# A change to a kernel

A Trainium2 kernel in raw Bass. Each change is traced through the code before it is run; then its result is given, and at the end why.

## The inputs

From the reference program:

~~~python
kernel_name = 'mk_rec_standalone_d1_rec_r8_0d486d'
~~~

The reference program's inputs, by name, type and shape:

~~~text
r_cont_features: float32 [1024, 20]
r_item_id: int32 [1024]
r_past_interactions: int32 [1024, 10]
r_price_rank: int32 [1024]
r_city: int32 [1024]
r_last_item: int32 [1024]
r_impression_index: int32 [1024]
r_past_interactions_sess: int32 [1024, 30]
r_past_actions_sess: int32 [1024, 30]
r_last_click_item: int32 [1024]
r_last_click_impression: int32 [1024]
r_last_interact_index: int32 [1024]
r_neighbor_prices: float32 [1024, 25]
r_city_platform: int32 [1024]
L0_rec_mask: bool [1024, 10]
L0_rec_emb_item: float32 [62500, 128]
L0_rec_emb_price: float32 [30, 128]
L0_rec_emb_city: float32 [6250, 128]
L0_rec_emb_imp: float32 [30, 128]
L0_rec_emb_act: float32 [10, 128]
L0_rec_emb_cp: float32 [7500, 128]
L0_rec_gru_wih0: float32 [2, 192, 256]
L0_rec_gru_whh0: float32 [2, 192, 64]
L0_rec_gru_bih0: float32 [2, 192]
L0_rec_gru_bhh0: float32 [2, 192]
L0_rec_gru_wih1: float32 [2, 192, 128]
L0_rec_gru_whh1: float32 [2, 192, 64]
L0_rec_gru_bih1: float32 [2, 192]
L0_rec_gru_bhh1: float32 [2, 192]
L0_rec_bn_g: float32 [1920]
L0_rec_bn_b: float32 [1920]
L0_rec_w1: float32 [1852, 1920]
L0_rec_b1: float32 [1852]
L0_rec_w2: float32 [256, 1920]
L0_rec_b2: float32 [256]
L0_rec_wout: float32 [256]
L0_rec_bout: float32 []
~~~

## The kernel

This version passes the check below. Parts that the changes do not touch are left out, as marked.

~~~python
from contextlib import ExitStack
import concourse.bass as bass
from concourse import mybir
ALU = mybir.AluOpType
ACT = mybir.ActivationFunctionType
F32 = mybir.dt.float32
F32R = mybir.dt.float32r
BF16 = mybir.dt.bfloat16
I32 = mybir.dt.int32
U32 = mybir.dt.uint32
P = 128
H = 64
T = 30
B = 1024
BT = B // P
C = 2
CW = B // C
PAIRS = T // 2
PEEL = 3
OWN = PAIRS - PEEL
NPAST = 10
FT = 15
MT = 15
H1 = 1852
N2 = 256
EPS = 1e-5
V_ITEM, V_CITY, V_CP, V_PRICE, V_IMP, V_ACT = 62500, 6250, 7500, 30, 30, 10
SMALL = T + 4
G_ITEM, G_LAST, G_LCI, G_CITY, G_CP, G_POOL = range(6)
(X_ITEM, X_POOL, X_PRICE, X_CITY, X_LAST, X_IMP, X_INTER, X_ILAST, X_SESS, X_LCI, X_LCIMP, X_LII, X_ILC,
 X_IMPL, X_CP) = range(15)
R_CONT, R_NEIGH, R_CONT2, R_SUM2, R_SQ, R_SECOND = 0, 20, 64, 96, 97, 98
N_CONT, N_NEIGH = 20, 25
def rec_kernel(nc, d, out):
    xT_dram = nc.dram_tensor("session_x_T", (T, P, B), F32, kind="Internal").ap()
    h0_dram = nc.dram_tensor("layer0_h_T", (T, P, B), F32, kind="Internal").ap()
    small_dram = nc.dram_tensor("small_ids", (SMALL, B), BF16, kind="Internal").ap()
    ctx = ExitStack()
    with ctx:
        def sb(name, shape, dt=F32):
            return ctx.enter_context(nc.sbuf_tensor(name, shape, dt))
        def sem(name):
            return ctx.enter_context(nc.semaphore(name))
        ident = sb("ident", [P, P])
        ones = sb("ones", [P, 1])
        cmp_act = sb("cmp_act", [2 * 32, 1])
        cmp_emb = sb("cmp_emb", [90, 1])
        small_lim = sb("small_lim", [SMALL, 2])
        wx = [sb(f"wx{l}", [P, 2, 3, H]) for l in range(2)]
        wa = sb("wa", [P, 2, 3, H])
# ... lines 51 to 55 left out
        act_T = sb("act_T", [P, V_ACT])
        act_tab = sb("act_tab", [64, 3, 2 * H], BF16)
        emb_s = sb("emb_s", [30, 2, P])
        emb_tab = sb("emb_tab", [90, 2, P], BF16)
        bn1 = sb("bn1", [P, 2, FT])
        bn2 = sb("bn2", [P, 2, MT + 1])
        b1 = sb("b1", [P, MT])
# ... lines 63 to 66 left out
        NCOL = T + NPAST + 5
# ... lines 68 to 70 left out
        other = sb("other", [P, B])
        mv1 = sb("mv1", [P, FT, 2])
        st = sb("st", [P, FT, 2, 6])
        std = sb("std", [P, FT])
        ac = sb("ac", [P, 2, FT])
# ... lines 76 to 79 left out
        w2r = sb("w2r", [P, 3, N2])
        w1r = sb("w1r", [P, 2, FT, P])
        with nc.sbuf_tensor("XH", [P, FT, B], F32) as XH:
            pass
        x_lo = sb("x_lo", [P, FT, B], F32R)
        with ExitStack() as gru:
            def gb(name, shape, dt=F32):
                return gru.enter_context(nc.sbuf_tensor(name, shape, dt))
# ... lines 88 to 93 left out
            act_rows = gb("act_rows", [64, 2, B], BF16)
            E = gb("E", [P, 6, BT, P])
            work = gb("work", [P, 14 * B])
        x_hi = sb("x_hi", [P, FT, B], F32R)
        h1 = sb("h1", [P, 2, B])
        w_hi = sb("w_hi", [P, 2, FT, P], F32R)
        w_lo = sb("w_lo", [P, 2, FT, P], F32R)
        r, z, n, zc = (XH[:, k, :].rearrange("p (c b) -> p c b", c=C) for k in (9, 10, 11, 14))
        xs = work[:, 0:4 * B].rearrange("p (par f b) -> p par f b", par=2, f=2)
        xe = work[:, 4 * B:8 * B].rearrange("p (par f b) -> p par f b", par=2, f=2)
# ... lines 104 to 112 left out
        part = XH[0:V_ACT, 5, 0:3 * 6 * H // 2].bitcast(BF16).rearrange("p (k n) -> p k n", k=3)
        emb_rest = XH[0:30, 9, 0:2 * 2 * P].rearrange("p (k e n) -> p k e n", k=2, e=2)
        emb_part = XH[0:30, 10, 0:3 * P].bitcast(BF16).rearrange("p (k e n) -> p k e n", k=3, e=2)
        feat_rows = XH[0:90, 6:8, :].rearrange("p a b -> p (a b)").bitcast(BF16).rearrange("p (k b) -> p k b", k=4)
        feat_oh = XH[0:90, 12:14, :].rearrange("p a b -> p (a b)").bitcast(BF16).rearrange("p (k b) -> p k b", k=4)
        sq = work[:, 0:B]
        srow = work[0:1, B:4 * B].rearrange("p (k b) -> p k b", k=3)
        s_sb = work[0:1, 4 * B:5 * B]
        h2 = h1
        y = other[0:1, :]
        ps = ctx.enter_context(nc.psum_tensor("ps", [P, 8, CW], F32))
        ps_r, ps_z, ps_xn = ps[:, 0:2, :], ps[:, 2:4, :], ps[:, 4:6, :]
        ps_t = ps[:, 7, :]
        def ps_hn(c, own):
            return ps[:, 6 + c * own, :]
# ... lines 128 to 132 left out
        s_parts = sem("act_table_parts_placed")
# ... lines 134 to 155 left out
        s_frow = sem("feature_rows_loaded")
        s_foh = sem("feature_onehots")
        s_fx = sem("feature_vector_ops")
        s_sq = sem("feature_square")
# ... lines 160 to 162 left out
        s_oth2 = sem("other_sums_placed")
        s_c2 = sem("cont_squared")
        s_sqrt = sem("deviation")
        s_app = sem("features_normalised")
        s_w1 = [sem(f"w1_loaded{i}") for i in range(2)]
        s_hi, s_lo = sem("w1_high_part"), sem("w1_low_part")
        s_xhi = sem("x_high_part")
        s_m1 = sem("dense1_product")
        s_m1e = sem("dense1_relu")
        s_bn = sem("second_norm_step")
        s_dev = sem("second_deviation")
        s_norm = sem("tile_normalised")
        s_w2 = [sem(f"w2_loaded{i}") for i in range(3)]
        s_m2 = sem("dense2_product")
# ... lines 177 to 179 left out
        s_out = sem("output_stored")
        s_tick_pool, s_tick_sp = sem("tick_pool"), sem("tick_sp")
        s_tick_act, s_tick_dve = sem("tick_act"), sem("tick_dve")
        N_W = 19
        L1N = 2 * T
        def col(j):
            return ids_ok[:, j * BT:(j + 1) * BT]
        block = ctx.enter_context(nc.Block())
        @block.sync
        def _(sp):
# ... lines 190 to 192 left out
            for dst, src in ((ident[:], d["ident"]), (cmp_act[:], d["cmp_act"]), (cmp_emb[:], d["cmp_emb"]),
                             (wx[0][:], d["wih0"][0:P]), (wa[:], d["wih0"][P:2 * P]), (wx[1][:], d["wih1"]),
                             (bih[:], d["bih"]), (bhh[:], d["bhh"]), (act_T[:], d["act_T"]),
                             (emb_s[:, 0, :], d["emb_price"]), (emb_s[:, 1, :], d["emb_imp"]),
                             (bn1[:], d["bn1"]), (bn2[:], d["bn2"]), (b1[:], d["b1"]), (b2[:], d["b2"])):
                sp.dma_start(dst, src).then_inc(s_pre_w, 16)
            sp.wait_ge(s_dve, 1)
            for l in range(2):
# ... lines 201 to 205 left out
            for k in range(3):
                for f in range(2):
                    sp.dma_start(act_tab[32 * f + 10 * k:32 * f + 10 * k + 10, :, f * H:(f + 1) * H],
                                 part[:, k, :].rearrange("p (f g n) -> p f g n", f=2, g=3)[:, f]).then_inc(s_parts, 16)
                sp.dma_start(emb_tab[30 * k:30 * k + 30, :, :], emb_part[:, k, :, :]).then_inc(s_parts, 16)
            def load_x(S, par):
                sp.dma_start(xs[:, par, 0, :], xT_dram[S]).then_inc(s_xs[par], 16)
                sp.dma_start(xs[:, par, 1, :], xT_dram[T - 1 - S]).then_inc(s_xs[par], 16)
            def load_actions(S, par):
                sp.dma_start(act_rows[0:32, par, :], small_dram[S].partition_broadcast(32)).then_inc(s_ar[par], 16)
                sp.dma_start(act_rows[32:64, par, :], small_dram[T - 1 - S].partition_broadcast(32)).then_inc(s_ar[par], 16)
            def load1(S, par):
                sp.dma_start(xs[:, par, 0, :], h0_dram[S]).then_inc(s_xs[par], 16)
                sp.dma_start(xs[:, par, 1, :], h0_dram[T - 1 - S]).then_inc(s_xs[par], 16)
            def store_h(S):
                for c in range(C):
                    sp.wait_ge(s_h, 2 * S + c + 3)
                    sp.dma_start(h0_dram[S, 0:H, c * CW:(c + 1) * CW], h[0:H, c, :]).then_inc(s_hs[c], 16)
                    sp.dma_start(h0_dram[T - 1 - S, H:P, c * CW:(c + 1) * CW], h[H:P, c, :]).then_inc(s_hs[c], 16)
# ... lines 225 to 228 left out
            with sp.Fori(0, (T // 2 - PEEL) // 2) as i:
                for u in range(2):
                    S = i * 2 + u
# ... lines 232 to 240 left out
            with sp.Fori((T // 2 - PEEL) // 2, T // 2 - 1) as i:
                for u in range(2):
                    S = i * 2 + u
# ... lines 244 to 259 left out
            with sp.Fori(0, T // 2 - 1) as i:
                for u in range(2):
                    S = i * 2 + u
                    sp.wait_ge(s_px, S * 2 + 2 + L1N)
                    load1(S + 1, (u + 1) % 2)
            sp.wait_ge(s_px, 2 * (T - 2) + 2 + L1N)
            load1(T - 1, 1)
            for k in range(4):
                sp.dma_start(feat_rows[:, k, :], small_dram[T + k].partition_broadcast(90)).then_inc(s_frow, 16)
            sp.wait_ge(s_c2, 1)
            sp.dma_start(other[R_CONT:R_CONT + N_CONT, :], d["cont_T"]).then_inc(s_oth, 16)
            sp.dma_start(other[R_NEIGH:R_NEIGH + N_NEIGH, :], d["neigh_T"]).then_inc(s_oth, 16)
# ... lines 272 to 281 left out
            with sp.Fori(0, MT // 2) as i:
                for u in range(2):
                    m = i * 2 + u
                    sp.wait_ge(s_lo, m + 1)
                    sp.dma_start(w1r[:, u], d["w1"][m + 2]).then_inc(s_w1[u], 16)
                    sp.wait_ge(s_m2, m + 2)
                    sp.dma_start(w2r[:, u], d["w2"][:, m + 2]).then_inc(s_w2[u], 16)
            sp.wait_ge(s_w2[1], 16 * (MT // 2 + 1))
            sp.wait_ge(s_ye, 1)
# ... lines 291 to 293 left out
        def _(pool):
            pool.wait_ge(s_idok, 3)
            def gather(dst, idx, table, done):
                pool.indirect_dma_start(dst, None, table,
                                        bass.IndirectOffsetOnAxis(ap=idx.bitcast(U32), axis=0)).then_inc(done, 16)
            def gather_pair(j, par, first=False):
                nc.gpsimd.tensor_copy(ids_now[:, par, :], ids_ok[:, bass.ds(j * (2 * BT), 2 * BT)]).then_inc(s_now, 1)
                pool.wait_ge(s_now, j + 1)
                pool.sem_inc(s_tick_pool, 1)
                for f in range(2):
                    for b in range(BT):
                        gather(ring[:, par, f, b, :], ids_now[:, par, f * BT + b:f * BT + b + 1], d["emb_item"],
                               s_gath[par])
            gather_pair(0, 0)
            gather_pair(1, 1)
            with pool.Fori(1, PAIRS // 2) as i:
                for u in range(2):
                    j = i * 2 + u
                    pool.wait_ge(s_t, (j - 1) * 4)
                    gather_pair(j, u)
            pool.wait_ge(s_t, (PAIRS - 2) * 4)
            gather_pair(PAIRS - 1, 0)
            for b in range(BT):
                gather(E[:, G_POOL, b, :], col(T)[:, b:b + 1], d["emb_item"], s_fring)
            pool.wait_ge(s_t, PAIRS * 4)
            with pool.Fori(1, NPAST) as k:
                pool.wait_ge(s_fpool, k)
                nc.gpsimd.tensor_copy(ids_now[:, 1, 0:BT], ids_ok[:, bass.ds((k + T) * BT, BT)]).then_inc(s_fnow, 1)
                pool.wait_ge(s_fnow, k)
                pool.sem_inc(s_tick_pool, 1)
                for b in range(BT):
                    gather(ring[:, 1, 0, b, :], ids_now[:, 1, b:b + 1], d["emb_item"], s_fring)
            at = T + NPAST
            for slot, table in ((G_ITEM, "emb_item"), (G_LAST, "emb_item"), (G_LCI, "emb_item"),
                                (G_CITY, "emb_city"), (G_CP, "emb_cp")):
                for b in range(BT):
                    gather(E[:, slot, b, :], col(at + slot)[:, b:b + 1], d[table], s_fgath)
        @block.tensor
        def _(pe):
            pe.wait_ge(s_pre_w, 16 * N_W)
            pe.wait_ge(s_dve, 5)
            nc.tensor.matmul(ps_hn(0, 0)[0:V_ACT, 0:384], act_T[:], wa[:].rearrange("p f g n -> p (f g n)"),
                             start=True, stop=True).then_inc(s_tabps, 1)
            def transpose_quarter(q, par, w_gath, w_ev):
                if q == 0:
                    pe.wait_ge(s_gath[par], w_gath)
                pe.wait_ge(s_ev, w_ev)
                f, half = q // 2, q % 2
                for k in range(4):
                    last = nc.tensor.transpose(ps_t[:, k * P:(k + 1) * P], ring[:, par, f, 4 * half + k, :], ident[:])
                last.then_inc(s_t, 1)
# ... lines 345 to 359 left out
                def part(w, rhs, g, bank, start=False, stop=False):
                    return nc.tensor.matmul(bank, w[:, l, g, :], rhs[:, c, :], start=start, stop=stop,
                                            skip_group_check=True)
# ... lines 363 to 380 left out
            with pe.Fori(0, (T // 2 - PEEL) // 2) as i:
                for u in range(2):
                    S = i * 2 + u
# ... lines 384 to 397 left out
            with pe.Fori((T // 2 - PEEL) // 2, T // 2) as i:
                for u in range(2):
                    S = i * 2 + u
# ... lines 401 to 405 left out
            with pe.Fori(T // 2, T) as i:
                for u in range(2):
                    S = i * 2 + u
# ... lines 409 to 428 left out
                                                start=True, stop=True)
                last.then_inc(s_ft, 1)
            pe.wait_ge(s_fe, 10)
            for k in range(6):
                for half in range(2):
                    last = nc.tensor.matmul(ps[0:1, half, :], ones[:], XH[:, k, half * CW:(half + 1) * CW],
                                            start=(k == 0), stop=(k == 5))
            for k in range(6):
                pe.wait_ge(s_sq, k + 1)
                for half in range(2):
                    last = nc.tensor.matmul(ps[0:1, 2 + half, :], ones[:], sq[:, half * CW:(half + 1) * CW],
                                            start=(k == 0), stop=(k == 5))
                last.then_inc(s_sqp, 1)
            def dense1(m, par, w_m1e):
                pe.wait_ge(s_lo, m + 1)
                pe.wait_ge(s_m1e, w_m1e)
                for half in range(2):
                    bank = ps[:, 4 + 2 * par + half, :]
                    cols = slice(half * CW, (half + 1) * CW)
                    for k in range(FT):
                        if isinstance(m, int) and m == 0 and half == 0:
                            pe.wait_ge(s_app, k + 1)
                        nc.tensor.matmul(bank, w_lo[:, par, k, :], x_hi[:, k, cols], start=(k == 0), stop=False)
                        nc.tensor.matmul(bank, w_hi[:, par, k, :], x_lo[:, k, cols], start=False, stop=False)
                        last = nc.tensor.matmul(bank, w_hi[:, par, k, :], x_hi[:, k, cols], start=False,
                                                stop=(k == FT - 1))
                    last.then_inc(s_m1, 1)
            def dense2(w_norm, slot, w_w2, rhs, start=False, stop=False):
                pe.wait_ge(s_norm, w_norm)
                pe.wait_ge(s_w2[slot], w_w2)
                for m2 in range(2):
                    for half in range(2):
                        last = nc.tensor.matmul(ps[:, 2 * m2 + half, :], w2r[:, slot, m2 * P:(m2 + 1) * P],
                                                rhs[:, half * CW:(half + 1) * CW], start=start, stop=stop,
                                                skip_group_check=True)
                last.then_inc(s_m2, 1)
            dense1(0, 0, 2)
            dense2(1, 2, 16, other, start=True)
            with pe.Fori(0, MT // 2) as i:
                for u in range(2):
                    m = i * 2 + u
                    dense1(m + 1, 1 - u, m * 2 + 2)
                    dense2(m + 2, u, (i + 1) * 16, h1[:, u, :])
            dense2(MT + 1, 0, 16 * (MT // 2 + 1), h1[:, 0, :], stop=True)
            pe.wait_ge(s_m2e, 4)
            for half in range(2):
                for m in range(2):
# ... lines 476 to 479 left out
        def _(act):
            act.wait_ge(s_pre_w, 16 * N_W)
            act.wait_ge(s_dve, 5)
            def evacuate(j, q, par):
                act.wait_ge(s_t, j * 4 + q + 1)
                nc.scalar.activation(xe[:, par, q // 2, (q % 2) * CW:(q % 2 + 1) * CW], ps_t, ACT.Copy).then_inc(s_ev, 1)
            def store_pair(j, par):
                act.wait_ge(s_ev, j * 4 + 5)
                act.dma_start(xT_dram[j], xe[:, par, 0, :]).then_inc(s_xd[par], 16)
                act.dma_start(xT_dram[T - 1 - j], xe[:, par, 1, :]).then_inc(s_xd[par], 16)
            def gates(l, c, N):
                act.wait_ge(s_pr, N + 1)
                nc.scalar.activation(r[:, c, :], ps_r[:, c, :], ACT.Sigmoid, bias=brz[:, l, 0:1]).then_inc(s_r, 1)
                act.wait_ge(s_pz, N + 1)
                nc.scalar.activation(z[:, c, :], ps_z[:, c, :], ACT.Sigmoid, bias=brz[:, l, 1:2]).then_inc(s_z, 1)
                nc.scalar.activation(zc[:, c, :], ps_z[:, c, :], ACT.Sigmoid, bias=brz_neg[:, l, 1:2], scale=-1.0)\
                    .then_inc(s_zc, 1)
            def new(l, c, N):
                act.wait_ge(s_t2, N + 3)
                nc.scalar.activation(n[:, c, :], t_buf[:, c, :], ACT.Tanh, bias=bih[:, l, 2:3]).then_inc(s_n, 1)
            def high(l, c, N):
                act.wait_ge(s_h, N + 3 + 2 * l)
                nc.scalar.activation(h_hi[:, c, :], h[:, c, :], ACT.Copy).then_inc(s_hhi, 1)
# ... lines 503 to 509 left out
            with act.Fori(0, (T // 2 - PEEL) // 2) as i:
                for u in range(2):
                    S = i * 2 + u
# ... lines 513 to 535 left out
                nc.scalar.activation(XH[:, x, :], ps[:, bk:bk + 2, :].rearrange("p a b -> p (a b)"), ACT.Copy)\
                    .then_inc(s_fe, 1)
            act.wait_ge(s_fe, 10)
            for k in range(6):
                if k:
                    act.wait_ge(s_sqp, k)
                nc.scalar.activation(sq, XH[:, k, :], ACT.Square).then_inc(s_sq, 1)
            act.wait_ge(s_oth, 64)
            nc.scalar.activation(other[R_CONT2:R_CONT2 + N_CONT, :], other[R_CONT:R_CONT + N_CONT, :], ACT.Square)\
                .then_inc(s_c2, 1)
# ... lines 546 to 549 left out
            def split_hi(m, par, w_w1, w_m1):
                act.wait_ge(s_w1[par], w_w1)
                if w_m1 is not None:
                    act.wait_ge(s_m1, w_m1)
                nc.scalar.activation(w_hi[:, par], w1r[:, par], ACT.Copy).then_inc(s_hi, 1)
            split_hi(0, 0, 16, None)
            for k in range(FT):
                nc.scalar.activation(XH[:, k, :], XH[:, k, :], ACT.Identity, bias=std[:, k:k + 1],
                                     scale=ac[:, 0, k:k + 1]).then_inc(s_xhi, 1)
                act.wait_ge(s_xhi, 2 * k + 1)
                nc.scalar.activation(x_hi[:, k, :], XH[:, k, :], ACT.Copy).then_inc(s_xhi, 1)
            split_hi(1, 1, 16, None)
            def deviation(par, w_bn):
                act.wait_ge(s_bn, w_bn)
                nc.scalar.activation(fold2[:, par, 0:1], fold2[:, par, 0:1], ACT.Sqrt).then_inc(s_dev, 1)
            def relu1(m, par):
                act.wait_ge(s_m2, m)
                for half in range(2):
                    act.wait_ge(s_m1, m * 2 + half + 1)
                    act.sem_inc(s_tick_act, 1)
                    nc.scalar.activation(h1[:, par, half * CW:(half + 1) * CW], ps[:, 4 + 2 * par + half, :], ACT.Relu,
                                         bias=b1[:, bass.ds(m, 1)]).then_inc(s_m1e, 1)
                deviation(par, m * 7 + 10)
            deviation(0, 3)
            with act.Fori(0, MT // 2) as i:
                for u in range(2):
                    m = i * 2 + u
                    relu1(m, u)
                    split_hi(m + 2, u, (i + 2) * 16, m * 2 + 2)
            relu1(MT - 1, 0)
            act.wait_ge(s_m2, MT + 1)
            for m in range(2):
                for half in range(2):
                    nc.scalar.activation(h2[:, m, half * CW:(half + 1) * CW], ps[:, 2 * m + half, :], ACT.Relu,
# ... lines 584 to 588 left out
        def _(dve):
            V = nc.vector
            for l in range(2):
                last = V.memset(wh[l][:], 0.0)
            last.then_inc(s_dve, 1)
            V.memset(act_tab[:], 0.0)
            V.memset(ones[:], 1.0)
            V.memset(h[:], 0.0).then_inc(s_h, 2)
            V.memset(h_hi[:].bitcast(F32), 0.0).then_inc(s_hhi, 2)
            V.memset(h_lo[:].bitcast(F32), 0.0).then_inc(s_hlo, 2)
# ... lines 599 to 636 left out
            def link(ins):
                ins.then_inc(s_dve, 1)
                count[0] += 1
                dve.wait_ge(s_dve, count[0])
# ... lines 641 to 647 left out
            def build_onehot(S, par, w_rows):
                dve.wait_ge(s_ar[par], w_rows)
                dve.wait_ge(s_px, S * 2)
                V.tensor_scalar(onehot[:, par, :], act_rows[:, par, :], cmp_act[:], None, ALU.is_equal).then_inc(s_oh, 1)
# ... lines 652 to 668 left out
            def low(l, c, N):
                dve.wait_ge(s_hhi, N + 3 + 2 * l)
                V.tensor_tensor(h_lo[:, c, :], h[:, c, :], h_hi[:, c, :], ALU.subtract).then_inc(s_hlo, 1)
            build_onehot(0, 0, 32)
            def past_max(k):
                dve.wait_ge(s_fring, (k + 1) * (16 * BT))
                dve.wait_ge(s_fpool, k)
                V.tensor_tensor(E[:, G_POOL], E[:, G_POOL], ring[:, 1, 0], ALU.max).then_inc(s_fpool, 1)
            with dve.Fori(0, OWN // 2) as i:
                for u in range(2):
                    S = i * 2 + u
# ... lines 680 to 684 left out
            with dve.Fori(OWN // 2, T // 2 - 1) as i:
                for u in range(2):
                    S = i * 2 + u
# ... lines 688 to 708 left out
            def cell_max(c, N):
                cell(1, c, N, None)
                dve.wait_ge(s_h, N + 5)
                dve.wait_ge(s_max, N - (2 * T - 2))
                V.tensor_tensor(XH[:, X_SESS, c * CW:(c + 1) * CW], XH[:, X_SESS, c * CW:(c + 1) * CW],
                                h[:, c, :], ALU.max).then_inc(s_max, 1)
                low(1, c, N)
# ... lines 716 to 737 left out
            def stats(src, k):
                for half in range(2):
                    last = V.bn_stats(st[:, k, half, :], src[:, half * CW:(half + 1) * CW])
                return last
            def fold(mv, bn, count, w):
                V.tensor_scalar(tmp[:, 0:count], mv[:, 0:count, 1], EPS, None, ALU.add).then_inc(s_fx, 1)
                dve.wait_ge(s_sqrt, 1 if w == 6 else 2)
                V.reciprocal(std[:, 0:count], tmp[:, 0:count]).then_inc(s_fx, 1)
                dve.wait_ge(s_fx, w + 1)
                V.tensor_tensor(ac[:, 0, 0:count], std[:, 0:count], bn[:, 0, 0:count], ALU.mult).then_inc(s_fx, 1)
                dve.wait_ge(s_fx, w + 2)
                V.tensor_tensor(ac[:, 1, 0:count], ac[:, 0, 0:count], mv[:, 0:count, 0], ALU.mult).then_inc(s_fx, 1)
                dve.wait_ge(s_fx, w + 3)
                V.tensor_tensor(std[:, 0:count], bn[:, 1, 0:count], ac[:, 1, 0:count], ALU.subtract).then_inc(s_fx, 1)
# ... lines 752 to 757 left out
            last.then_inc(s_fx, 1)
            dve.wait_ge(s_fx, 5)
            fold(mv1, bn1, FT, 6)
            def split_lo(m, par, w_m1):
                if w_m1 is not None:
                    dve.wait_ge(s_m1, w_m1)
                dve.wait_ge(s_hi, m + 1)
                V.tensor_tensor(w_lo[:, par], w1r[:, par], w_hi[:, par], ALU.subtract).then_inc(s_lo, 1)
            def normalise(par, m, src, col, at):
                for half in range(2):
                    if m is not None:
                        dve.wait_ge(s_m1e, m * 2 + half + 3)
                    last = V.bn_stats(st2[:, par, half, :], src[:, half * CW:(half + 1) * CW])
                last.then_inc(s_bn, 1)
                dve.wait_ge(s_bn, at + 1)
                dve.sem_inc(s_tick_dve, 1)
                V.bn_aggr(mv2[:, par, :], st2[:, par].rearrange("p a b -> p (a b)")).then_inc(s_bn, 1)
                dve.wait_ge(s_bn, at + 2)
                V.tensor_scalar(fold2[:, par, 0:1], mv2[:, par, 1:2], EPS, None, ALU.add).then_inc(s_bn, 1)
                dve.wait_ge(s_dev, 1 if m is None else m + 2)
                V.reciprocal(fold2[:, par, 1:2], fold2[:, par, 0:1]).then_inc(s_bn, 1)
                dve.wait_ge(s_bn, at + 4)
                V.tensor_tensor(fold2[:, par, 2:3], fold2[:, par, 1:2], bn2[:, 0, col], ALU.mult).then_inc(s_bn, 1)
                dve.wait_ge(s_bn, at + 5)
                V.tensor_tensor(fold2[:, par, 3:4], fold2[:, par, 2:3], mv2[:, par, 0:1], ALU.mult).then_inc(s_bn, 1)
                dve.wait_ge(s_bn, at + 6)
                V.tensor_tensor(fold2[:, par, 4:5], bn2[:, 1, col], fold2[:, par, 3:4], ALU.subtract).then_inc(s_bn, 1)
                dve.wait_ge(s_bn, at + 7)
                V.tensor_scalar(src, src, fold2[:, par, 2:3], fold2[:, par, 4:5], ALU.mult, ALU.add).then_inc(s_norm, 1)
            dve.wait_ge(s_oth2, 48)
            split_lo(0, 0, None)
            for k in range(FT):
                dve.wait_ge(s_xhi, 2 * k + 2)
                V.tensor_tensor(x_lo[:, k, :], XH[:, k, :], x_hi[:, k, :], ALU.subtract).then_inc(s_app, 1)
            split_lo(1, 1, None)
            dve.wait_ge(s_c2, 2)
            normalise(0, None, other[:], slice(MT, MT + 1), 0)
            with dve.Fori(0, MT // 2) as i:
                for u in range(2):
                    m = i * 2 + u
                    normalise(u, m, h1[:, u, :], bass.ds(m, 1), m * 7 + 7)
                    split_lo(m + 2, u, m * 2 + 2)
            normalise(0, MT - 1, h1[:, 0, :], slice(MT - 1, MT), 7 * MT)
FEATURES = ((G_ITEM, X_ITEM), (G_POOL, X_POOL), (G_LAST, X_LAST), (G_LCI, X_LCI), (G_CITY, X_CITY), (G_CP, X_CP),
            (0, X_PRICE), (1, X_IMP), (1, X_LCIMP), (1, X_LII))
def kernel(**a):
    import numpy as np
# ... lines 805 to 808 left out
    def w(name):
        return v["L0_rec_" + name]
    def tiles(x):
        x = x.reshape(B, -1)
        return x.reshape(BT, P, -1).transpose(1, 2, 0)
    sess = v["r_past_interactions_sess"]
    order = [t for j in range(PAIRS) for t in (j, T - 1 - j)]
    cols = [tiles(sess[:, order]), tiles(v["r_past_interactions"])]
# ... lines 817 to 822 left out
    def wih(x):
        return x.transpose(2, 0, 1).reshape(x.shape[2], 2, 3, H)
    def gates(x0, x1):
        return np.stack([x.reshape(2, 3, H).transpose(0, 2, 1).reshape(P, 3) for x in (x0, x1)], axis=1)
    def other(x, axis):
        x = np.moveaxis(x, axis, 0)
        res = np.zeros((MT * P + P,) + x.shape[1:], x.dtype)
        res[0:H1] = x[N_CONT:N_CONT + H1]
        o = MT * P
        e = N_CONT + H1
        res[o + R_CONT:o + R_CONT + N_CONT] = x[0:N_CONT]
        for k, dst in enumerate((R_SUM2, R_SQ, R_SECOND)):
            res[o + dst] = x[e + k]
        res[o + R_CONT2:o + R_CONT2 + N_CONT] = x[e + 3:e + 3 + N_CONT]
        res[o + R_NEIGH:o + R_NEIGH + N_NEIGH] = x[e + 3 + N_CONT:]
        return res
    w1 = np.zeros(((MT + 1) * P, FT * P), np.float32)
    w1[0:H1] = w("w1")
    b1 = np.zeros((MT * P,), np.float32)
    b1[0:H1] = w("b1")
    arrays = {
        "ids": ids,
        "small": small,
        "small_lim": np.stack([vocab, vocab - 1], axis=1),
        "ident": np.eye(P, dtype=np.float32),
        "cmp_act": np.where(row % 32 < 30, row % 32 % 10, -1).astype(np.float32)[:, None],
        "cmp_emb": (np.arange(90) % 30).astype(np.float32)[:, None],
        "wih0": wih(w("gru_wih0")),
        "wih1": wih(w("gru_wih1")),
        "whh0": wih(w("gru_whh0")).transpose(1, 0, 2, 3),
# ... lines 853 to 855 left out
        "act_T": w("emb_act").T,
        "emb_price": w("emb_price"),
        "emb_imp": w("emb_imp"),
        "emb_item": w("emb_item"),
        "emb_city": w("emb_city"),
        "emb_cp": w("emb_cp"),
        "bn1": np.stack([w("bn_g"), w("bn_b")]).reshape(2, FT, P).transpose(2, 0, 1),
        "bn2": np.stack([other(w("bn_g"), 0), other(w("bn_b"), 0)]).reshape(2, MT + 1, P).transpose(2, 0, 1),
        "w1": w1.reshape(MT + 1, P, FT, P).transpose(0, 3, 2, 1),
        "b1": b1.reshape(MT, P).T,
        "w2": other(w("w2"), 1).reshape(MT + 1, P, N2).transpose(1, 0, 2),
        "b2": w("b2").reshape(2, P).T,
# ... lines 868 to 874 left out
    aps = {k: nc.dram_tensor("in_" + k, x.shape, mybir.dt.from_np(x.dtype), kind="ExternalInput").ap()
           for k, x in arrays.items()}
    out = nc.dram_tensor("out", (1, B), F32, kind="ExternalOutput").ap()
# ... lines 878 to 881 left out
~~~

## The check

Each version is built for the chip and then run in the instruction-level simulator with its race detector on. The run must end, and the outputs must be finite and agree with the reference within bounds. A version can fail by a data race, a semaphore race, a deadlock, NaN or inf, wrong values, a read of memory that it has not written, or a refusal by the build. The simulator fills memory that was never written with NaN and refuses most reads of bytes that still belong to an earlier tile. The race detector takes semaphore waits and drains, with what follows from them, as order. Queue order serves between TensorE's matmuls and transposes, except in the row-tile case below; on another engine it does not order a compute instruction's write after an earlier compute instruction's read, whatever the distance. It also counts as data races, when nothing orders them, two engines on one PSUM bank and 32-partition quadrant, reads included; two matmuls from different row tiles of one tiling mode into one bank and quadrant; and two Pool instructions in which different Q7 cores both read or both write the same 16 partitions, the cores being counted from each operand's start partition. A wait on an engine's compute instruction covers its earlier compute instructions. Most reads of SBUF or PSUM bytes last written under another tensor's name are refused, padding included.

## Change 1, to the kernel above

~~~diff
--- before.py
+++ after.py
@@ -27,8 +27,14 @@
 V_ITEM, V_CITY, V_CP, V_PRICE, V_IMP, V_ACT = 62500, 6250, 7500, 30, 30, 10
 SMALL = T + 4
 G_ITEM, G_LAST, G_LCI, G_CITY, G_CP, G_POOL = range(6)
-(X_ITEM, X_POOL, X_PRICE, X_CITY, X_LAST, X_IMP, X_INTER, X_ILAST, X_SESS, X_LCI, X_LCIMP, X_LII, X_ILC,
- X_IMPL, X_CP) = range(15)
+(X_ITEM, X_POOL, X_CITY, X_LAST, X_INTER, X_ILAST, X_SESS, X_LCI, X_ILC, X_IMPL, X_CP,
+ X_PRICE, X_IMP, X_LCIMP, X_LII) = range(FT)
+REFERENCE_TILES = (X_ITEM, X_POOL, X_PRICE, X_CITY, X_LAST, X_IMP, X_INTER, X_ILAST, X_SESS, X_LCI, X_LCIMP,
+                   X_LII, X_ILC, X_IMPL, X_CP)
+NS = 4
+FD = FT - NS
+ROWS = 96
+V_SMALL = 30
 R_CONT, R_NEIGH, R_CONT2, R_SUM2, R_SQ, R_SECOND = 0, 20, 64, 96, 97, 98
 N_CONT, N_NEIGH = 20, 25
 def rec_kernel(nc, d, out):
@@ -44,7 +50,7 @@
         ident = sb("ident", [P, P])
         ones = sb("ones", [P, 1])
         cmp_act = sb("cmp_act", [2 * 32, 1])
-        cmp_emb = sb("cmp_emb", [90, 1])
+        cmp_emb = sb("cmp_emb", [ROWS, 1])
         small_lim = sb("small_lim", [SMALL, 2])
         wx = [sb(f"wx{l}", [P, 2, 3, H]) for l in range(2)]
         wa = sb("wa", [P, 2, 3, H])
@@ -56,7 +62,9 @@
         act_T = sb("act_T", [P, V_ACT])
         act_tab = sb("act_tab", [64, 3, 2 * H], BF16)
         emb_s = sb("emb_s", [30, 2, P])
-        emb_tab = sb("emb_tab", [90, 2, P], BF16)
+        emb_tab = sb("emb_tab", [ROWS, 2, P], BF16)
+        emb_T = sb("emb_T", [P, 2, V_SMALL])
+        emb_n = sb("emb_n", [P, NS, V_SMALL])
         bn1 = sb("bn1", [P, 2, FT])
         bn2 = sb("bn2", [P, 2, MT + 1])
         b1 = sb("b1", [P, MT])
@@ -81,7 +89,8 @@
         w1r = sb("w1r", [P, 2, FT, P])
         with nc.sbuf_tensor("XH", [P, FT, B], F32) as XH:
             pass
-        x_lo = sb("x_lo", [P, FT, B], F32R)
+        x_lo = sb("x_lo", [P, FD, B], F32R)
+        sb("XH_rest", [P, NS, B])
         with ExitStack() as gru:
             def gb(name, shape, dt=F32):
                 return gru.enter_context(nc.sbuf_tensor(name, shape, dt))
@@ -94,10 +103,18 @@
             act_rows = gb("act_rows", [64, 2, B], BF16)
             E = gb("E", [P, 6, BT, P])
             work = gb("work", [P, 14 * B])
-        x_hi = sb("x_hi", [P, FT, B], F32R)
+        x_hi = sb("x_hi", [P, FD, B], F32R)
         h1 = sb("h1", [P, 2, B])
-        w_hi = sb("w_hi", [P, 2, FT, P], F32R)
-        w_lo = sb("w_lo", [P, 2, FT, P], F32R)
+        w_hi = sb("w_hi", [P, 2, FD, P], F32R)
+        w_lo = sb("w_lo", [P, 2, FD, P], F32R)
+        w2_hi = sb("w2_hi", [P, N2], F32R)
+        w2_lo = sb("w2_lo", [P, N2], F32R)
+        tab = sb("tab", [ROWS, 2, NS * P], BF16)
+        tab_rest = sb("tab_rest", [V_SMALL, 2, NS * P])
+        tab_mid = sb("tab_mid", [V_SMALL, NS * P], BF16)
+        feat_oh = sb("feat_oh", [ROWS, NS, B], BF16)
+        y_hi = sb("y_hi", [P, B], F32R)
+        y_lo = sb("y_lo", [P, B], F32R)
         r, z, n, zc = (XH[:, k, :].rearrange("p (c b) -> p c b", c=C) for k in (9, 10, 11, 14))
         xs = work[:, 0:4 * B].rearrange("p (par f b) -> p par f b", par=2, f=2)
         xe = work[:, 4 * B:8 * B].rearrange("p (par f b) -> p par f b", par=2, f=2)
@@ -113,8 +130,7 @@
         part = XH[0:V_ACT, 5, 0:3 * 6 * H // 2].bitcast(BF16).rearrange("p (k n) -> p k n", k=3)
         emb_rest = XH[0:30, 9, 0:2 * 2 * P].rearrange("p (k e n) -> p k e n", k=2, e=2)
         emb_part = XH[0:30, 10, 0:3 * P].bitcast(BF16).rearrange("p (k e n) -> p k e n", k=3, e=2)
-        feat_rows = XH[0:90, 6:8, :].rearrange("p a b -> p (a b)").bitcast(BF16).rearrange("p (k b) -> p k b", k=4)
-        feat_oh = XH[0:90, 12:14, :].rearrange("p a b -> p (a b)").bitcast(BF16).rearrange("p (k b) -> p k b", k=4)
+        feat_rows = XH[0:ROWS, 4:6, :].rearrange("p a b -> p (a b)").bitcast(BF16).rearrange("p (k b) -> p k b", k=4)
         sq = work[:, 0:B]
         srow = work[0:1, B:4 * B].rearrange("p (k b) -> p k b", k=3)
         s_sb = work[0:1, 4 * B:5 * B]
@@ -169,6 +185,12 @@
         s_xhi = sem("x_high_part")
         s_m1 = sem("dense1_product")
         s_m1e = sem("dense1_relu")
+        s_nact, s_ndve, s_npool = sem("normalised_by_act"), sem("normalised_by_dve"), sem("normalised_by_pool")
+        s_embn = sem("small_tables_normalised")
+        s_tp = sem("table_product")
+        s_tab = sem("table_parts")
+        s_yhi, s_ylo = sem("second_input_high_part"), sem("second_input_and_weights_low_parts")
+        s_w2hi = sem("w2_high_part")
         s_bn = sem("second_norm_step")
         s_dev = sem("second_deviation")
         s_norm = sem("tile_normalised")
@@ -180,8 +202,9 @@
         s_out = sem("output_stored")
         s_tick_pool, s_tick_sp = sem("tick_pool"), sem("tick_sp")
         s_tick_act, s_tick_dve = sem("tick_act"), sem("tick_dve")
-        N_W = 19
+        N_W = 20
         L1N = 2 * T
+        BY_POOL, BY_ACT, BY_DVE = (1, 3, 5, 7, 9), (0, 4, 8), (2, 6, 10)
         def col(j):
             return ids_ok[:, j * BT:(j + 1) * BT]
         block = ctx.enter_context(nc.Block())
@@ -194,6 +217,7 @@
                              (wx[0][:], d["wih0"][0:P]), (wa[:], d["wih0"][P:2 * P]), (wx[1][:], d["wih1"]),
                              (bih[:], d["bih"]), (bhh[:], d["bhh"]), (act_T[:], d["act_T"]),
                              (emb_s[:, 0, :], d["emb_price"]), (emb_s[:, 1, :], d["emb_imp"]),
+                             (emb_T[:], d["emb_T"]),
                              (bn1[:], d["bn1"]), (bn2[:], d["bn2"]), (b1[:], d["b1"]), (b2[:], d["b2"])):
                 sp.dma_start(dst, src).then_inc(s_pre_w, 16)
             sp.wait_ge(s_dve, 1)
@@ -207,7 +231,7 @@
                 for f in range(2):
                     sp.dma_start(act_tab[32 * f + 10 * k:32 * f + 10 * k + 10, :, f * H:(f + 1) * H],
                                  part[:, k, :].rearrange("p (f g n) -> p f g n", f=2, g=3)[:, f]).then_inc(s_parts, 16)
-                sp.dma_start(emb_tab[30 * k:30 * k + 30, :, :], emb_part[:, k, :, :]).then_inc(s_parts, 16)
+                sp.dma_start(emb_tab[32 * k:32 * k + V_SMALL, :, :], emb_part[:, k, :, :]).then_inc(s_parts, 16)
             def load_x(S, par):
                 sp.dma_start(xs[:, par, 0, :], xT_dram[S]).then_inc(s_xs[par], 16)
                 sp.dma_start(xs[:, par, 1, :], xT_dram[T - 1 - S]).then_inc(s_xs[par], 16)
@@ -265,7 +289,7 @@
             sp.wait_ge(s_px, 2 * (T - 2) + 2 + L1N)
             load1(T - 1, 1)
             for k in range(4):
-                sp.dma_start(feat_rows[:, k, :], small_dram[T + k].partition_broadcast(90)).then_inc(s_frow, 16)
+                sp.dma_start(feat_rows[:, k, :], small_dram[T + k].partition_broadcast(ROWS)).then_inc(s_frow, 16)
             sp.wait_ge(s_c2, 1)
             sp.dma_start(other[R_CONT:R_CONT + N_CONT, :], d["cont_T"]).then_inc(s_oth, 16)
             sp.dma_start(other[R_NEIGH:R_NEIGH + N_NEIGH, :], d["neigh_T"]).then_inc(s_oth, 16)
@@ -283,8 +307,10 @@
                 for u in range(2):
                     m = i * 2 + u
                     sp.wait_ge(s_lo, m + 1)
+                    sp.sem_inc(s_tick_sp, 1)
+                    sp.wait_ge(s_tp, m + 1)
                     sp.dma_start(w1r[:, u], d["w1"][m + 2]).then_inc(s_w1[u], 16)
-                    sp.wait_ge(s_m2, m + 2)
+                    sp.wait_ge(s_ylo, m + 2)
                     sp.dma_start(w2r[:, u], d["w2"][:, m + 2]).then_inc(s_w2[u], 16)
             sp.wait_ge(s_w2[1], 16 * (MT // 2 + 1))
             sp.wait_ge(s_ye, 1)
@@ -328,6 +354,10 @@
                                 (G_CITY, "emb_city"), (G_CP, "emb_cp")):
                 for b in range(BT):
                     gather(E[:, slot, b, :], col(at + slot)[:, b:b + 1], d[table], s_fgath)
+            pool.wait_ge(s_fx, 10)
+            for k in BY_POOL:
+                nc.gpsimd.tensor_scalar(XH[:, k, :], XH[:, k, :], ac[:, 0, k:k + 1], std[:, k:k + 1],
+                                        ALU.mult, ALU.add).then_inc(s_npool, 1)
         @block.tensor
         def _(pe):
             pe.wait_ge(s_pre_w, 16 * N_W)
@@ -429,9 +459,9 @@
                                                 start=True, stop=True)
                 last.then_inc(s_ft, 1)
             pe.wait_ge(s_fe, 10)
-            for k in range(6):
+            for k, x in enumerate(REFERENCE_TILES[0:6]):
                 for half in range(2):
-                    last = nc.tensor.matmul(ps[0:1, half, :], ones[:], XH[:, k, half * CW:(half + 1) * CW],
+                    last = nc.tensor.matmul(ps[0:1, half, :], ones[:], XH[:, x, half * CW:(half + 1) * CW],
                                             start=(k == 0), stop=(k == 5))
             for k in range(6):
                 pe.wait_ge(s_sq, k + 1)
@@ -439,37 +469,60 @@
                     last = nc.tensor.matmul(ps[0:1, 2 + half, :], ones[:], sq[:, half * CW:(half + 1) * CW],
                                             start=(k == 0), stop=(k == 5))
                 last.then_inc(s_sqp, 1)
-            def dense1(m, par, w_m1e):
+            def table_product(par, w_w1, w_m1e):
+                pe.wait_ge(s_w1[par], w_w1)
+                pe.wait_ge(s_m1e, w_m1e)
+                for t in range(NS):
+                    last = nc.tensor.matmul(ps[0:V_SMALL, 4 + 2 * par, t * P:(t + 1) * P], emb_n[:, t, :],
+                                            w1r[:, par, FD + t, :], start=True, stop=True)
+                last.then_inc(s_tp, 1)
+            def feature_products(par, half, k):
+                bank, cols = ps[:, 4 + 2 * par + half, :], slice(half * CW, (half + 1) * CW)
+                for w, x in ((w_lo, x_hi), (w_hi, x_lo), (w_hi, x_hi)):
+                    nc.tensor.matmul(bank, w[:, par, k, :], x[:, k, cols], start=(k == 0 and w is w_lo), stop=False,
+                                     skip_group_check=True)
+            def onehot_products(par, half):
+                for t in range(NS):
+                    last = nc.tensor.matmul(ps[:, 4 + 2 * par + half, :], tab[:, par, t * P:(t + 1) * P],
+                                            feat_oh[:, t, half * CW:(half + 1) * CW], start=False, stop=(t == NS - 1),
+                                            skip_group_check=True)
+                last.then_inc(s_m1, 1)
+            def dense1(m, par, w_w1, w_m1e):
                 pe.wait_ge(s_lo, m + 1)
-                pe.wait_ge(s_m1e, w_m1e)
+                pe.wait_ge(s_tab, 6 * m + 6)
                 for half in range(2):
-                    bank = ps[:, 4 + 2 * par + half, :]
-                    cols = slice(half * CW, (half + 1) * CW)
-                    for k in range(FT):
-                        if isinstance(m, int) and m == 0 and half == 0:
-                            pe.wait_ge(s_app, k + 1)
-                        nc.tensor.matmul(bank, w_lo[:, par, k, :], x_hi[:, k, cols], start=(k == 0), stop=False)
-                        nc.tensor.matmul(bank, w_hi[:, par, k, :], x_lo[:, k, cols], start=False, stop=False)
-                        last = nc.tensor.matmul(bank, w_hi[:, par, k, :], x_hi[:, k, cols], start=False,
-                                                stop=(k == FT - 1))
-                    last.then_inc(s_m1, 1)
-            def dense2(w_norm, slot, w_w2, rhs, start=False, stop=False):
-                pe.wait_ge(s_norm, w_norm)
-                pe.wait_ge(s_w2[slot], w_w2)
-                for m2 in range(2):
-                    for half in range(2):
-                        last = nc.tensor.matmul(ps[:, 2 * m2 + half, :], w2r[:, slot, m2 * P:(m2 + 1) * P],
-                                                rhs[:, half * CW:(half + 1) * CW], start=start, stop=stop,
-                                                skip_group_check=True)
+                    for k in range(FD):
+                        feature_products(par, half, k)
+                    onehot_products(par, half)
+                    if half == 0:
+                        table_product(1 - par, w_w1, w_m1e)
+            def dense2(n, start=False, stop=False):
+                pe.wait_ge(s_ylo, n)
+                for w, x in ((w2_lo, y_hi), (w2_hi, y_lo), (w2_hi, y_hi)):
+                    for m2 in range(2):
+                        for half in range(2):
+                            last = nc.tensor.matmul(ps[:, 2 * m2 + half, :], w[:, m2 * P:(m2 + 1) * P],
+                                                    x[:, half * CW:(half + 1) * CW], start=(start and w is w2_lo),
+                                                    stop=(stop and w is w2_hi and x is y_hi), skip_group_check=True)
                 last.then_inc(s_m2, 1)
-            dense1(0, 0, 2)
-            dense2(1, 2, 16, other, start=True)
+            pe.wait_ge(s_embn, 1)
+            table_product(0, 16, 2)
+            table_product(1, 16, 2)
+            pe.wait_ge(s_lo, 1)
+            pe.wait_ge(s_tab, 6)
+            for k in range(FD):
+                pe.wait_ge(s_app, k + 1)
+                for half in range(2):
+                    feature_products(0, half, k)
+            for half in range(2):
+                onehot_products(0, half)
+            dense2(1, start=True)
             with pe.Fori(0, MT // 2) as i:
                 for u in range(2):
                     m = i * 2 + u
-                    dense1(m + 1, 1 - u, m * 2 + 2)
-                    dense2(m + 2, u, (i + 1) * 16, h1[:, u, :])
-            dense2(MT + 1, 0, 16 * (MT // 2 + 1), h1[:, 0, :], stop=True)
+                    dense1(m + 1, 1 - u, i * 16 + 32, m * 2 + 4)
+                    dense2(m + 2)
+            dense2(MT + 1, stop=True)
             pe.wait_ge(s_m2e, 4)
             for half in range(2):
                 for m in range(2):
@@ -536,10 +589,10 @@
                 nc.scalar.activation(XH[:, x, :], ps[:, bk:bk + 2, :].rearrange("p a b -> p (a b)"), ACT.Copy)\
                     .then_inc(s_fe, 1)
             act.wait_ge(s_fe, 10)
-            for k in range(6):
+            for k, x in enumerate(REFERENCE_TILES[0:6]):
                 if k:
                     act.wait_ge(s_sqp, k)
-                nc.scalar.activation(sq, XH[:, k, :], ACT.Square).then_inc(s_sq, 1)
+                nc.scalar.activation(sq, XH[:, x, :], ACT.Square).then_inc(s_sq, 1)
             act.wait_ge(s_oth, 64)
             nc.scalar.activation(other[R_CONT2:R_CONT2 + N_CONT, :], other[R_CONT:R_CONT + N_CONT, :], ACT.Square)\
                 .then_inc(s_c2, 1)
@@ -551,19 +604,28 @@
                 act.wait_ge(s_w1[par], w_w1)
                 if w_m1 is not None:
                     act.wait_ge(s_m1, w_m1)
-                nc.scalar.activation(w_hi[:, par], w1r[:, par], ACT.Copy).then_inc(s_hi, 1)
+                nc.scalar.activation(w_hi[:, par], w1r[:, par, 0:FD], ACT.Copy).then_inc(s_hi, 1)
             split_hi(0, 0, 16, None)
-            for k in range(FT):
-                nc.scalar.activation(XH[:, k, :], XH[:, k, :], ACT.Identity, bias=std[:, k:k + 1],
-                                     scale=ac[:, 0, k:k + 1]).then_inc(s_xhi, 1)
-                act.wait_ge(s_xhi, 2 * k + 1)
+            for k in range(FD):
+                if k in BY_ACT:
+                    nc.scalar.activation(XH[:, k, :], XH[:, k, :], ACT.Identity, bias=std[:, k:k + 1],
+                                         scale=ac[:, 0, k:k + 1]).then_inc(s_nact, 1)
+                for done, engine_tiles in ((s_nact, BY_ACT), (s_ndve, BY_DVE), (s_npool, BY_POOL)):
+                    if k in engine_tiles:
+                        act.wait_ge(done, engine_tiles.index(k) + 1)
                 nc.scalar.activation(x_hi[:, k, :], XH[:, k, :], ACT.Copy).then_inc(s_xhi, 1)
             split_hi(1, 1, 16, None)
             def deviation(par, w_bn):
                 act.wait_ge(s_bn, w_bn)
                 nc.scalar.activation(fold2[:, par, 0:1], fold2[:, par, 0:1], ACT.Sqrt).then_inc(s_dev, 1)
+            def second_high(n, src):
+                act.wait_ge(s_norm, n)
+                act.sem_inc(s_tick_act, 1)
+                if not isinstance(n, int) or n > 1:
+                    act.wait_ge(s_m2, n - 1)
+                nc.scalar.activation(y_hi[:], src, ACT.Copy).then_inc(s_yhi, 1)
             def relu1(m, par):
-                act.wait_ge(s_m2, m)
+                act.wait_ge(s_ylo, m)
                 for half in range(2):
                     act.wait_ge(s_m1, m * 2 + half + 1)
                     act.sem_inc(s_tick_act, 1)
@@ -571,12 +633,15 @@
                                          bias=b1[:, bass.ds(m, 1)]).then_inc(s_m1e, 1)
                 deviation(par, m * 7 + 10)
             deviation(0, 3)
+            second_high(1, other[:])
             with act.Fori(0, MT // 2) as i:
                 for u in range(2):
                     m = i * 2 + u
                     relu1(m, u)
                     split_hi(m + 2, u, (i + 2) * 16, m * 2 + 2)
+                    second_high(m + 2, h1[:, u, :])
             relu1(MT - 1, 0)
+            second_high(MT + 1, h1[:, 0, :])
             act.wait_ge(s_m2, MT + 1)
             for m in range(2):
                 for half in range(2):
@@ -592,6 +657,7 @@
                 last = V.memset(wh[l][:], 0.0)
             last.then_inc(s_dve, 1)
             V.memset(act_tab[:], 0.0)
+            V.memset(emb_tab[:], 0.0)
             V.memset(ones[:], 1.0)
             V.memset(h[:], 0.0).then_inc(s_h, 2)
             V.memset(h_hi[:].bitcast(F32), 0.0).then_inc(s_hhi, 2)
@@ -758,11 +824,16 @@
             last.then_inc(s_fx, 1)
             dve.wait_ge(s_fx, 5)
             fold(mv1, bn1, FT, 6)
+            dve.wait_ge(s_fx, 10)
+            for t, table in enumerate((0, 1, 1, 1)):
+                last = V.tensor_scalar(emb_n[:, t, :], emb_T[:, table, :], ac[:, 0, FD + t:FD + t + 1],
+                                       std[:, FD + t:FD + t + 1], ALU.mult, ALU.add)
+            last.then_inc(s_embn, 1)
             def split_lo(m, par, w_m1):
                 if w_m1 is not None:
                     dve.wait_ge(s_m1, w_m1)
                 dve.wait_ge(s_hi, m + 1)
-                V.tensor_tensor(w_lo[:, par], w1r[:, par], w_hi[:, par], ALU.subtract).then_inc(s_lo, 1)
+                V.tensor_tensor(w_lo[:, par], w1r[:, par, 0:FD], w_hi[:, par], ALU.subtract).then_inc(s_lo, 1)
             def normalise(par, m, src, col, at):
                 for half in range(2):
                     if m is not None:
@@ -784,20 +855,59 @@
                 V.tensor_tensor(fold2[:, par, 4:5], bn2[:, 1, col], fold2[:, par, 3:4], ALU.subtract).then_inc(s_bn, 1)
                 dve.wait_ge(s_bn, at + 7)
                 V.tensor_scalar(src, src, fold2[:, par, 2:3], fold2[:, par, 4:5], ALU.mult, ALU.add).then_inc(s_norm, 1)
+            def tables(m, par, w_m1):
+                def step(k, ins):
+                    ins.then_inc(s_tab, 1)
+                    dve.wait_ge(s_tab, m * 6 + k)
+                    dve.sem_inc(s_tick_dve, 1)
+                dve.wait_ge(s_tp, m + 1)
+                dve.sem_inc(s_tick_dve, 1)
+                if w_m1 is not None:
+                    dve.wait_ge(s_m1, w_m1)
+                src = ps[0:V_SMALL, 4 + 2 * par, :]
+                step(1, V.tensor_copy(tab[0:V_SMALL, par, :], src))
+                step(2, V.tensor_tensor(tab_rest[:, 0, :], src, tab[0:V_SMALL, par, :], ALU.subtract))
+                step(3, V.tensor_copy(tab_mid[:], tab_rest[:, 0, :]))
+                V.tensor_copy(tab[32:32 + V_SMALL, par, :], tab_mid[:]).then_inc(s_tab, 1)
+                step(5, V.tensor_tensor(tab_rest[:, 1, :], tab_rest[:, 0, :], tab_mid[:], ALU.subtract))
+                V.tensor_copy(tab[64:64 + V_SMALL, par, :], tab_rest[:, 1, :]).then_inc(s_tab, 1)
+            def second_low(n, slot, w_w2, src):
+                dve.wait_ge(s_w2[slot], w_w2)
+                dve.sem_inc(s_tick_dve, 1)
+                if not isinstance(n, int) or n > 1:
+                    dve.wait_ge(s_m2, n - 1)
+                V.tensor_copy(w2_hi[:], w2r[:, slot, :]).then_inc(s_w2hi, 1)
+                dve.wait_ge(s_yhi, n)
+                V.tensor_tensor(y_lo[:], src, y_hi[:], ALU.subtract)
+                dve.wait_ge(s_w2hi, n)
+                V.tensor_tensor(w2_lo[:], w2r[:, slot, :], w2_hi[:], ALU.subtract).then_inc(s_ylo, 1)
+            def normalise_feature(k):
+                V.tensor_scalar(XH[:, k, :], XH[:, k, :], ac[:, 0, k:k + 1], std[:, k:k + 1], ALU.mult, ALU.add)\
+                    .then_inc(s_ndve, 1)
+            normalise_feature(BY_DVE[0])
             dve.wait_ge(s_oth2, 48)
+            V.memset(tab[:], 0.0)
             split_lo(0, 0, None)
-            for k in range(FT):
-                dve.wait_ge(s_xhi, 2 * k + 2)
+            tables(0, 0, None)
+            for k in range(FD):
+                if k in BY_DVE and k != BY_DVE[-1]:
+                    normalise_feature(BY_DVE[BY_DVE.index(k) + 1])
+                dve.wait_ge(s_xhi, k + 1)
                 V.tensor_tensor(x_lo[:, k, :], XH[:, k, :], x_hi[:, k, :], ALU.subtract).then_inc(s_app, 1)
             split_lo(1, 1, None)
+            tables(1, 1, None)
             dve.wait_ge(s_c2, 2)
             normalise(0, None, other[:], slice(MT, MT + 1), 0)
+            second_low(1, 2, 16, other[:])
             with dve.Fori(0, MT // 2) as i:
                 for u in range(2):
                     m = i * 2 + u
                     normalise(u, m, h1[:, u, :], bass.ds(m, 1), m * 7 + 7)
+                    second_low(m + 2, u, (i + 1) * 16, h1[:, u, :])
                     split_lo(m + 2, u, m * 2 + 2)
+                    tables(m + 2, u, m * 2 + 2)
             normalise(0, MT - 1, h1[:, 0, :], slice(MT - 1, MT), 7 * MT)
+            second_low(MT + 1, 0, 16 * (MT // 2 + 1), h1[:, 0, :])
 FEATURES = ((G_ITEM, X_ITEM), (G_POOL, X_POOL), (G_LAST, X_LAST), (G_LCI, X_LCI), (G_CITY, X_CITY), (G_CP, X_CP),
             (0, X_PRICE), (1, X_IMP), (1, X_LCIMP), (1, X_LII))
 def kernel(**a):
@@ -836,6 +946,7 @@
         res[o + R_CONT2:o + R_CONT2 + N_CONT] = x[e + 3:e + 3 + N_CONT]
         res[o + R_NEIGH:o + R_NEIGH + N_NEIGH] = x[e + 3 + N_CONT:]
         return res
+    in_memory = [REFERENCE_TILES.index(k) for k in range(FT)]
     w1 = np.zeros(((MT + 1) * P, FT * P), np.float32)
     w1[0:H1] = w("w1")
     b1 = np.zeros((MT * P,), np.float32)
@@ -846,7 +957,7 @@
         "small_lim": np.stack([vocab, vocab - 1], axis=1),
         "ident": np.eye(P, dtype=np.float32),
         "cmp_act": np.where(row % 32 < 30, row % 32 % 10, -1).astype(np.float32)[:, None],
-        "cmp_emb": (np.arange(90) % 30).astype(np.float32)[:, None],
+        "cmp_emb": np.where(np.arange(ROWS) % 32 < V_SMALL, np.arange(ROWS) % 32, -1).astype(np.float32)[:, None],
         "wih0": wih(w("gru_wih0")),
         "wih1": wih(w("gru_wih1")),
         "whh0": wih(w("gru_whh0")).transpose(1, 0, 2, 3),
@@ -856,12 +967,13 @@
         "act_T": w("emb_act").T,
         "emb_price": w("emb_price"),
         "emb_imp": w("emb_imp"),
+        "emb_T": np.stack([w("emb_price").T, w("emb_imp").T], axis=1),
         "emb_item": w("emb_item"),
         "emb_city": w("emb_city"),
         "emb_cp": w("emb_cp"),
-        "bn1": np.stack([w("bn_g"), w("bn_b")]).reshape(2, FT, P).transpose(2, 0, 1),
+        "bn1": np.stack([w("bn_g"), w("bn_b")]).reshape(2, FT, P)[:, in_memory].transpose(2, 0, 1),
         "bn2": np.stack([other(w("bn_g"), 0), other(w("bn_b"), 0)]).reshape(2, MT + 1, P).transpose(2, 0, 1),
-        "w1": w1.reshape(MT + 1, P, FT, P).transpose(0, 3, 2, 1),
+        "w1": w1.reshape(MT + 1, P, FT, P)[:, :, in_memory].transpose(0, 3, 2, 1),
         "b1": b1.reshape(MT, P).T,
         "w2": other(w("w2"), 1).reshape(MT + 1, P, N2).transpose(1, 0, 2),
         "b2": w("b2").reshape(2, P).T,
~~~

### Trace

**1. Hunks in order.**
- Constants: feature tiles are renumbered, with PRICE, IMP, LCIMP, LII at 11..14. NS=4, FD=11, ROWS=96. X_SESS goes 8→6.
- SBUF: `emb_T`, `emb_n`. `x_lo`, `x_hi`, `w_hi`, `w_lo` shrink to 11 tiles. New after the GRU scope: `w2_hi/lo`, `tab*`, `feat_oh`, `y_hi/lo`. `feat_rows` moves to XH 4:6.
- Semaphores: nine new, and N_W=20.
- SP: loads `emb_T`, table rows at 32k, 96-row broadcasts, new waits in the weight loop.
- Pool: normalises tiles 1,3,5,7,9.
- PE: `table_product`, one-hot products, three-term `dense2`.
- ACT: splits 11 tiles, adds `second_high`.
- DVE: `emb_n`, `tables`, `second_low`, tiles 2,6,10.
- Host: permuted bn1 and w1, `emb_T`.

**2. Host order.** `in_memory[k]` is the reference position of memory tile k. It indexes the FT axis of bn1 and w1, so both follow XH. The tables `(0, 1, 1, 1)` match FEATURES for PRICE, IMP, LCIMP, LII. One DMA was added, 19+1 = 20 = N_W.

**3. Space.** The new post-GRU tensors take 45056+8192+22528+2048+2048+4096+1024+8192+8192 = 101376 bytes. The old ones took 100352. In the GRU scope `act_rows`, `E` and `work` alone are 86016, and left-out buffers of 16384 would bring it to 102400 if they lie there. Either way growth is about 1 KiB, plus 720 bytes for `emb_T` and `emb_n`. The full sum cannot be formed.

**4. Does a new overlay hit live GRU or row buffers?** `w_hi` now starts 53248 bytes into the region (69632 before), so it may cover `sq` and `srow`. `srow` spans 12288 bytes of `work`. In the old layout it met ACT-written `x_hi` or `w_hi` for every affordable scope size, since `h1` between them is only 8192. Whatever orders ACT after the `srow` reads must precede `split_hi(0, 0, 16, None)`, in the left-out lines before it, and still precedes the new writes. `feat_oh` lies at bytes 84992..93184, beyond the end of `s_sb` for a plausible scope size. The one-hot build and some of the slots in XH and `work` are left out, so X_SESS=6 and rows 4:6 against them cannot be checked here.

**5. Padding rows.** Are all 96 rows written? `V.memset(emb_tab[:], 0.0)` sits with the `act_tab` memset, ahead of the DVE part work. `V.memset(tab[:], 0.0)` fills rows 30, 31, 62, 63, 94, 95. `cmp_emb` is -1 there, so the one-hots are 0; `feat_rows` is broadcast to all 96.

**6. In-place tiles.** XH and `x_lo` share a base. For k=2, DVE normalises, ACT waits `s_ndve` 1 and copies to `x_hi`, then DVE waits `s_xhi` 3 and writes `x_lo[2]`. At k=2 DVE also issues tile 6, at k=6 tile 10, both before ACT needs them. For k=9 ACT waits `s_npool` 5, and DVE inherits that through `s_xhi` 10. Pool starts after `s_fx` 10, when `ac` and `std` are final and the statistics have been read. Its operands are SBUF only, all from partition 0.

**7. Table product, banks 4 and 6.** The prologue waits `s_embn` 1, `s_w1` 16, `s_m1e` 2, and fills all 512 columns of 30 partitions. Each `start=True` clears the bank's bits in one quadrant but not the data, and no matmul there accumulates, so four products can share a bank. In the loop, m=0: `dense1(1, 1, 32, 4)` uses banks 6, 7 and calls `table_product(0, 32, 4)` on bank 4. `relu1(0)` brings `s_m1e` from 2 to 4, so ACT has finished both halves. `s_w1[0]` = 32 is tile 2's load. At m=13: `table_product(1, 128, 30)`; slot 1 has 1+7 loads = 128, and `relu1(13)` gives 30.

**8. Could DVE and PE meet on the bank?** `tables(m)` waits `s_tp` m+1, reads the bank in steps 1 and 2, and ends at `s_tab` 6m+6. `dense1` waits `6 * m + 6` before writing it. The last, tile 15, is a zero tile: `s_tp` reaches 16, and the final `dense2(16)` waits `s_ylo` 16, issued after it on DVE, so the output matmul follows that read as well.

**9. Inside `tables`.** Before tile m the count is 6m, so `m * 6 + k` means step k. Copies 4 and 6 have no own wait, but step 5 waits 6m+5, covering 4. Copy 6 reads `tab_rest[:, 1]` after step 5's wait; its next overwrite follows the next tile's step-1 wait. `tab[par]` is overwritten only after `s_m1` 2m+2, when tile m's one-hot products are done. The memset of `tab` and the first copy to rows 0:30 are two DVE writes with queue order between them, no read in between. The check names only a write after a read as unordered by queue; the Trainium skill (PSUM — Partial Sum Buffer) calls VectorE's queue strict FIFO. A small doubt stays, since FIFO issue is not completion. Rows 32 and 64 come after step waits.

**10. Operand legality.** `src` is the only PSUM input per DVE instruction; the SBUF inputs of each two-input operation start at partition 0, and outputs at 32 and 64 have one input. One-hot matmuls use K=96 from partition 0, one row tile, bf16 both sides.

**11. Second layer.** n=1: DVE copies `w2_hi` from slot 2, waits `s_yhi` 1, forms `y_lo`, waits `s_w2hi` 1, forms `w2_lo`, increments `s_ylo`. That single increment covers `y_lo` too. For n=2, `s_m2` 1 means PE has read all four operands, and it implies `s_ylo` 1, so DVE's reads of `w2_hi` and `y_hi` are also complete before either is rewritten. SP reloads slot u after `s_ylo` m+2, the consumer of tile m. Last: slot 0 has 1+7 loads = 128 = `16 * (MT // 2 + 1)`.

**12. Is h1 released too early?** `relu1(m)` now waits `s_ylo` m, not `s_m2`. `dense2` no longer reads h1. Its last readers are `second_high` on ACT and `y_lo` on DVE; for tile m-2 both carry n=m, and `s_ylo` m implies `s_yhi` m. Closed.

**13. Circular wait?** In trip m, `relu1(m)` needs `s_m1` 2m+2 and `s_ylo` m, both from earlier trips. PE's `dense1(m+1)` needs tables(m+1), done in DVE trip m-1, and `relu1(m)`. `second_high(m+2)` needs `s_norm` m+2 and `s_m2` m+1. `second_low(m+2)` needs that, then `split_lo` and `tables(m+2)` need `s_hi` m+3 and `s_tp` m+3, which PE gives mid-`dense1(m+1)`. SP's w1 load waits for `s_lo` and `s_tp` m+1, behind the previous trip's `s_ylo` m+1. In the prologue, DVE gives `s_embn` before waiting `s_tp` 1. No cycle.

**14. Values.** Three bf16 parts carry an fp32 table, selected by three replicated one-hots; three f32r products replace the fp32 `dense2`. Only the smallest term is dropped, and `start` is on `w2_lo` alone.

**15. Weighing.** No fault was found in the printed lines. The riskiest new access is the table product into bank 4+2u between halves, closed by `pe.wait_ge(s_m1e, w_m1e)` with 2m+4 and by `pe.wait_ge(s_tab, 6 * m + 6)`. Residual risk is a data race through the hidden XH or `work` slots or the two `tab` writes. The forecast is a pass.

Verdict before the run: it passes the check (chance of passing: 75 in 100).

### Result

The version failed with a data race.

~~~text
RaceCondition: Single-core race (core 0)
WRITE(tab) without proper synchronization with prior op WRITE(tab) which is DVE instruction #937, but this WRITE is only synchronized with DVE instructions through #935.
Prior Instruction I-3019 : DVE Memset wait:S[other_sums_placed]>=48 out=[dt.uint32@tab_set:[[512, 96], [1, 512]]] mode=Const constant=0 
Current Instruction I-3024 : DVE TensorCopy out=[dt.bfloat16@tab_set:[[1024, 30], [1, 512]]] in=[dt.float32@ps_set+2048:[[4096, 30], [1, 512]]]  update:S[table_parts]++1
~~~

## Trying a fix

Step 9 weighed these two `tab` writes but trusted queue order. The prior write, DVE #937, is the added `V.memset(tab[:], 0.0)`, which increments nothing. The current write is step 1 of `tables(0, 0, None)`, on `tab`'s rows 0 to 29. Before it DVE waits for `s_hi` 1 and `s_tp` 1. The latter leads back through PE's `s_embn` 1 to the last `emb_n` write, #935 by the printed order; `normalise_feature(BY_DVE[0])` is then #936 and the memset #937, both uncovered. A repair can make DVE wait for something at or after the memset. `split_lo(0, 0, None)` follows it and already increments `s_lo`, so waiting for that moves no count. In the loop, the rewrites of `tab`, `y_lo` and `w2_lo` follow `s_m1` or `s_m2`, which cover their writers.

~~~diff
--- before.py
+++ after.py
@@ -889,4 +889,5 @@
             V.memset(tab[:], 0.0)
             split_lo(0, 0, None)
+            dve.wait_ge(s_lo, 1)
             tables(0, 0, None)
             for k in range(FD):
~~~

The wait for `s_lo` 1 covers `split_lo(0, 0, None)` and DVE's earlier instructions, the memset included, so the first copy of `tables(0, 0, None)` into `tab` becomes ordered. No count or space changes, and the wait needs only `s_hi` 1, which DVE has already taken, so it cannot close a cycle. Later increments of `s_lo` follow the wait on DVE. The remaining risk is a later fault in the dense loop or a left-out overlay; the printed waits there look closed. Chance of passing: 85 in 100.

The patched version passed the check.

The run confirms that the wait for `s_lo` 1 closes the race and that the printed counts still work out; the patched version was not run on a chip. It cures the fault by adding real order and leaves the change whole. It orders a little more than the fault needs: the first copy of `tables(0, 0, None)` now also waits for the write of `w_lo`, which it does not read. No second place to mend shows.

## Why change 1 failed

The deciding rule is the check's: order comes from waits and drains, with what follows from them, and queue order is granted between TensorE's matmuls and transposes, except in the row-tile case. The run shows that DVE's queue order did not serve for this write after a write, with one DVE instruction between them. Nothing protected these lines before the change, which brought in both `tab` and its memset.

Harm on a chip is unsettled. The Trainium skill (VectorE: DVE Perf Modes) reports stale same-engine reads after writes, removed by one intervening DVE operation, and `split_lo` is one here; those measurements are of reads, not of two writes.

The trace in hindsight. Step 9 went wrong. It found the exact pair and closed it with "two DVE writes with queue order between them, no read in between", because the check's text names only a write after a read as unordered. That read one stated case as the whole rule, although the sentence before it takes waits and drains as order. Strict FIFO issue was then used as completion, though the step itself noted the difference.

Following `s_tp` 1 back to `pe.wait_ge(s_embn, 1)`, and that to `last.then_inc(s_embn, 1)` ahead of the memset, would have shown before the run that no wait reaches the memset: it increments nothing itself, and `s_hi` 1 cannot cover `split_lo(0, 0, None)`, which waits for it. The increment of `s_lo` that the patched version waits for already stood between the two writes.

Step 5 credited the memset with filling the padding rows without asking who waits for it. Step 15 still listed "the two `tab` writes" as a residual risk but ranked it below the pass.

Step 3's "Either way growth is about 1 KiB" does not follow from its own totals: with left-out buffers of 16384 in the GRU scope, 102400 bytes exceed both 100352 and 101376, so the shared region would not grow. The failure does not turn on this.

To carry over. When a change adds a VectorE write to a buffer that a later VectorE instruction overwrites, in part or in whole, find a wait or a drain that covers the earlier write; a wait on a VectorE compute instruction issued after that write covers it too. Trace each intervening wait back to the increment it rests on, and do not rest the order on VectorE's queue alone.
